# A change to a kernel

A Trainium2 kernel in raw Bass. Each change is traced through the code before it is run; then its result is given, and at the end why.

## The inputs

The reference program's inputs, by name, type and shape:

~~~text
x: float32 [12500, 48]
src: int32 [200000]
dst: int32 [200000]
edge_attr_32: float32 [200000, 32]
edge_attr_48: float32 [200000, 48]
L0_gnn_W1: float32 [128, 128]
L0_gnn_b1: float32 [128]
L0_gnn_W2: float32 [128, 48]
L0_gnn_b2: float32 [48]
L1_gnn_eps: float32 [1]
~~~

## The kernel

This version passes the check below. Parts that the changes do not touch are left out, as marked.

~~~python
from contextlib import ExitStack
import concourse.bass as bass
from concourse import mybir
F32 = mybir.dt.float32
F32R = mybir.dt.float32r
I32 = mybir.dt.int32
U32 = mybir.dt.uint32
ALU = mybir.AluOpType
ACT = mybir.ActivationFunctionType
AX = mybir.AxisListType
N = 12500
D = 48
DE = 32
H = 128
E = 200000
P = 128
TILES = 4
GE = P * TILES
UNROLL = 4
WIN = 48
GROUPS = -(-E // GE)
ITERS = -(-GROUPS // UNROLL)
LAST = GROUPS - 1 - (ITERS - 1) * UNROLL
SLOTS = ITERS * UNROLL
EPAD = SLOTS * GE
HALVES = SLOTS // 2
CHUNKS = 10
CN = N // CHUNKS
CB = 10
NP = CN // CB
PAIRS = SLOTS // 2
PARTS = 2
PICKS = 3
HB = CB // 2
PIECES = 2 * CHUNKS
EARLY = CHUNKS - 1
NORM_ITER = ITERS - 1 - 2 * EARLY
ACCW = P * ITERS
XROWS = N + 1
TROWS = -(-(XROWS + P) // P) * P
NORM_EPS = 1e-5
UNITS = [(m, c) for m in range(PICKS) for c in range(CHUNKS)]
SHARES = (UNITS[0:8], UNITS[8:15], UNITS[15:23], UNITS[23:30])
ROUND = 1.5 * 2 ** 23
FIRST = 4
SRC_AT = PIECES * HB * D - SLOTS * TILES
# ... lines 47 to 49 left out
def build(nc, x, xT, src_tiles, dst_tiles, dst_groups, e32, e48, w1, w2, b1, b2, eps, ident, iota, center, normed,
          src_rows, src_columns, places, earlier, spare, out):
    ctx = ExitStack()
    with ctx:
        def sb(name, shape, dt=F32):
            return ctx.enter_context(nc.sbuf_tensor(name, shape, dt))
        def pb(name, shape, dt=F32):
            return ctx.enter_context(nc.psum_tensor(name, shape, dt))
        def sem(name):
            return ctx.enter_context(nc.semaphore(name))
        def sems(name, n):
            return [sem(f"{name}{k}") for k in range(n)]
        x1_dram = nc.dram_tensor("x1_dram", (N, D), F32, kind="Internal").ap()
        table = [nc.dram_tensor(f"table{n}_dram", (TROWS, D), F32, kind="Internal").ap() for n in range(2)]
        ident_sb = sb("ident_sb", [P, P])
        iota_sb = sb("iota_sb", [P, WIN])
# ... lines 66 to 68 left out
        b1_sb = sb("b1_sb", [H, 1])
# ... lines 70 to 90 left out
        w_edge = sb("w_edge", [P, UNROLL, H])
        edgeT = sb("edgeT", [P, 2, GE])
        hT = sb("hT", [H, 2, GE])
# ... lines 94 to 96 left out
        at_place = sb("at_place", [NP, PICKS, CHUNKS, P], F32R)
# ... lines 98 to 100 left out
        picked = sb("picked", [P, D, CB])
        x1_parts = sb("x1_parts", [NP, CHUNKS, PARTS, CB * D], F32R)
        acc = sb("acc", [P, ACCW])
        zero_table = acc[:, 0:TROWS // P * D]
        dst_t = sb("dst_t", [P, SLOTS * TILES], I32)[:, :]
        staged = sb("staged", [D, CN])
        feats = sb("feats", [NP, PIECES, HB * D])
        resid_sb = sb("resid_sb", [P, PIECES * HB * D])
        resid = resid_sb[0:NP, :].rearrange("p (c n) -> p c n", c=PIECES)
# ... lines 110 to 128 left out
        ps_h = [pb(f"ps_h{k}", [H, GE]) for k in range(2)]
        ps_awin = pb("ps_a", [P, H])
        ps_a = ps_awin[0:WIN, :]
        ps_iota = ps_awin[:, 0:WIN]
# ... lines 133 to 161 left out
        N_CONST = 15
        def layer_sems(n):
            per_slot = {"edges": 2, "window": UNROLL, "rows": UNROLL}
            counts = ("onehot", "awin", "stat", "trans", "edgeT", "pre", "h", "msgp", "sum", "msg", "seg", "acc",
                      "parts", "zeroed", "column", "row", "places", "ten", "picked", "staged", "nodes",
                      "resid", "square", "var", "std", "rstd", "norm")
            return {**{w: sems(f"s{n}_{w}", k) for w, k in per_slot.items()}, **{w: sem(f"s{n}_{w}") for w in counts}}
        def general_sems(n):
            counts = ("zeroed", "table", "idx", "edges", "dst", "rows", "trans", "edgeT", "pre", "h", "msgp", "sum",
                      "msg", "row", "same", "merged", "addend", "added", "step")
            return {w: sem(f"g{n}_{w}") for w in counts}
        S0, S1 = layer_sems(0), layer_sems(1)
        G0, G1 = general_sems(0), general_sems(1)
        block = ctx.enter_context(nc.Block())
        def wait_group(eng, s, i, u, back=0):
            if isinstance(i, int) and UNROLL * i + u - back < 0:
                return
            eng.wait_ge(s, i * UNROLL + (u - back + 1))
        def wait_count(eng, s, h, per, n):
            if isinstance(h, int) and per * h + n <= 0:
                return
            eng.wait_ge(s, h * per + n)
        def peeled(eng, body, count):
            body(0)
            with eng.Fori(1, count) as i:
                body(i)
        def chunk_of(i):
            late = i - NORM_ITER
            return divmod(late, 2) if 0 <= late < 2 * EARLY else None
        def layer(body):
            for i in range(ITERS):
                body(i, chunk_of(i))
        def number(piece, after=0):
            return piece[0] * 2 + (piece[1] + after)
        def gathered(S, u):
            return TILES - 1 if S is S1 and u < PICKS else TILES
        def groups_of(i):
            return range(LAST + 1 if last_iteration(i) else UNROLL)
        def first_iteration(i):
            return isinstance(i, int) and i == 0
        def last_iteration(i):
            return isinstance(i, int) and i == ITERS - 1
        def first_group(i, u):
            return first_iteration(i) and u == 0
        def last_group(i, u):
            return last_iteration(i) and u == LAST
        def first_nodes(eng, held, name, i):
            fresh = [eng.alloc_register(f"{name}{i}_{u}") for u in range(UNROLL)]
            eng.load(fresh, base_row[0:1, i * UNROLL:(i + 1) * UNROLL])
            values = [eng.snap(r, donate=True).with_bounds(min_val=0, max_val=N - WIN) for r in fresh]
            for r in held:
                eng.free_register(r)
            held[:] = fresh
            return values
        def by_width(eng, general, windowed):
            eng.wait_ge(s_known, 2)
            wide_groups = eng.value_load(n_wide_i[0:1, 0:1], min_val=0, max_val=SLOTS)
            with eng.If(wide_groups > 0):
                general()
            with eng.Else():
                windowed()
        def one(t, piece):
            return t[:, bass.ds(number(piece), 1)]
        def nodes_in_psum(piece):
            bank = ps_t[0] if piece == (EARLY, 1) else ps_nodes
            return bank[0:NP, 0:HB * D].unsqueeze(1)
        def chunks_of(nodes):
            return nodes.rearrange("p (c h) n -> p c (h n)", h=2)
        def by_chunk(sums):
            return sums[0:D, 0:N].rearrange("d (c n) -> d c n", c=CHUNKS)
        def by_node(dram):
            return dram.rearrange("(c p k) f -> p c (k f)", c=CHUNKS, p=NP)
        def store_chunk(sp, n, c):
            S, dram, nodes, done = ((S0, x1_dram, feats, s_x1), (S1, out, resid, s_out))[n]
            sp.wait_ge(S["norm"], number((c, 1), 1))
            sp.dma_start(by_node(dram)[:, bass.ds(c, 1)], chunks_of(nodes)[:, bass.ds(c, 1)]).then_inc(done, 16)
        @block.sync
        def _(sp):
            def load_e32(done, half, slot):
                sp.dma_start(edge[:, slot:slot + 2, :, 2 * D:P].rearrange("p g t f -> p (g t) f"),
                             e32[bass.ds(half, 1), :, :].rearrange("a p (t f) -> (a p) t f", f=DE)).then_inc(done, 16)
            def load_e48(done, half, slot):
                sp.dma_start(e48_sb[:, slot:slot + 2, :, :].rearrange("p g t f -> p (g t f)"),
                             e48[bass.ds(half, 1), :, :].rearrange("a p n -> (a p) n")).then_inc(done, 16)
# ... lines 246 to 251 left out
            def loads0(i, c):
                starts = first_nodes(sp, held, "first", i)
                for u in groups_of(i):
                    if u % 2 == 0:
                        wait_group(sp, S0["trans"], i, u + 1, back=UNROLL)
                        load_e32(S0["edges"][u // 2], i * 2 + u // 2, u)
                    else:
                        wait_group(sp, S0["awin"], i, u, back=UNROLL)
                    sp.dma_start(x_win[:, u, :], xT[:, bass.ds(starts[u], WIN)]).then_inc(S0["window"][u], 16)
                if c is not None:
                    store_chunk(sp, 0, c)
            def loads1(i, c):
                for h in range(2):
                    wait_group(sp, S1["sum"], i, 2 * h + 1, back=UNROLL)
                    load_e48(S1["edges"][h], i * 2 + h, 2 * h)
                if first_iteration(i):
                    store_chunk(sp, 0, EARLY)
                if c is not None:
                    store_chunk(sp, 1, c)
            def loads_and_stores(loads):
                for i in range(1, ITERS):
                    stored = i - NORM_ITER - 2
                    loads(i, stored // 2 if stored >= 0 and stored % 2 == 0 else None)
            def windowed():
                loads0(0, None)
                loads_and_stores(loads0)
                sp.wait_ge(S0["trans"], GROUPS)
                loads1(0, None)
                loads_and_stores(loads1)
                store_chunk(sp, 1, EARLY)
                sp.wait_ge(s_x1, 16 * CHUNKS)
                sp.wait_ge(s_out, 16 * CHUNKS)
            def general_layer(G, n):
                def loads(h):
                    wait_count(sp, G["added"], h, 32 * TILES, 0)
                    sp.dma_start(idx[:, 0:2, :].rearrange("p g t -> p (g t)"),
                                 src_tiles[:, bass.ds(h * 2 * TILES, 2 * TILES)]).then_inc(G["idx"], 16)
                    (load_e48 if n else load_e32)(G["edges"], h, 0)
                sp.wait_ge(G["zeroed"], 1)
# ... lines 291 to 310 left out
            def gather(cols, rows_of, index, done):
                pool.indirect_dma_start(out=cols, out_offset=None, in_=rows_of,
                                        in_offset=bass.IndirectOffsetOnAxis(ap=index, axis=0)).then_inc(done, 16)
            def src_of(i, u, t):
                return src_all[:, (i * UNROLL + u) * TILES + t:(i * UNROLL + u) * TILES + t + 1]
            def gathers(S, rows_of, read, i):
                for u in groups_of(i):
                    wait_group(pool, S[read], i, u, back=UNROLL)
                    pool.sem_inc(s_passed, 1)
                    for t in range(gathered(S, u)):
                        gather(edge[:, u, t, D:2 * D], rows_of, src_of(i, u, t), S["rows"][u])
            pool.wait_ge(s_first_src, 16)
            gathers(S0, x, "trans", 0)
            def windowed():
                def others(S, rows_of, read):
                    for i in range(1, ITERS):
                        if S is S0 and i == FIRST:
                            pool.wait_ge(s_src, 16)
                        gathers(S, rows_of, read, i)
                others(S0, x, "trans")
                pool.wait_ge(s_x1, 16 * CHUNKS)
                gathers(S1, x1_dram, "sum", 0)
                others(S1, x1_dram, "sum")
# ... lines 334 to 351 left out
            def general():
                for u in range(UNROLL):
                    pool.wait_ge(S0["rows"][u], 16 * TILES)
                general_layer(G0, 0)
                pool.wait_ge(s_x1, 16 * CHUNKS)
                general_layer(G1, 1)
            by_width(pool, general, windowed)
        @block.scalar
        def _(act):
# ... lines 361 to 371 left out
            def squares(S, slot, centred):
                nc.scalar.activation(square[:, slot:slot + 1, :], centred, ACT.Square).then_inc(S["square"], 1)
            def deviations(S, c):
                act.wait_ge(S["var"], number(c, 1))
                nc.scalar.activation(one(std, c), one(var, c), ACT.Sqrt, bias=norm_eps[0:NP, :], scale=1.0 / D).then_inc(S["std"], 1)
            def squares_of_sums(n, S, c):
                act.wait_ge(S["resid" if n else "nodes"], number(c, 1))
                squares(S, c[1], one(resid, c) if n else nodes_in_psum(c))
            def norm_steps_after(n, S, i, c, u):
                if c is not None and c[1] == 0 and u == 0:
                    act.wait_ge(S["acc"], i * UNROLL)
                    nc.scalar.activation(staged[:, :].unsqueeze(1), by_chunk(acc)[:, bass.ds(c[0], 1), :],
                                         ACT.Copy).then_inc(S["staged"], 1)
            def steps0(i, c):
                for u in groups_of(i):
                    wait_group(act, S0["trans"], i, u)
                    nc.scalar.activation(edgeT[:, u % 2, :], ps_t[u % 2][:, :], ACT.Copy).then_inc(S0["edgeT"], 1)
                    if c is not None and u == 2:
                        squares_of_sums(0, S0, c)
                    if c is not None and u == 3:
                        deviations(S0, c)
                    wait_group(act, S0["awin"], i, u)
                    nc.scalar.activation(w_edge[0:WIN, u, :], ps_a[:, :], ACT.Copy).then_inc(S0["stat"], 1)
                    wait_group(act, S0["pre"], i, u)
                    nc.scalar.activation(hT[:, u % 2, :], ps_h[u % 2][:, :], ACT.Relu, bias=b1_sb[:, :]).then_inc(S0["h"], 1)
                    norm_steps_after(0, S0, i, c, u)
            def place_column(j, m):
                if j == 1:
                    act.wait_ge(S1["row"], m + 1)
                nc.scalar.activation(place_col[:, m:m + 1], col_place[:, bass.ds(j * UNROLL + m, 1)], ACT.Copy).then_inc(S1["column"], 1)
            def steps1(i, c):
                for u in groups_of(i):
                    if u > 0 and not last_iteration(i):
                        place_column(i + 2, u - 1)
                    if c is not None and u == 3:
                        squares_of_sums(1, S1, c)
                    wait_group(act, S1["sum"], i, u)
                    nc.scalar.activation(msg[:, u, :, :], pre1[:, u, :, :], ACT.Relu).then_inc(S1["msg"], 1)
                    norm_steps_after(1, S1, i, c, u)
                    if c is not None and u == 3:
                        deviations(S1, c)
            def windowed():
                for n, S, steps in ((0, S0, steps0), (1, S1, steps1)):
                    layer(steps)
                    if n == 0:
                        nc.scalar.activation(ps_iota, iota_sb[:, :], ACT.Copy).then_inc(s_iota, 1)
                    for h in range(2):
                        squares_of_sums(n, S, (EARLY, h))
                    for h in range(2):
                        deviations(S, (EARLY, h))
                    if n == 0:
                        for j in range(2):
                            for m in range(PICKS):
                                place_column(j, m)
            def norm(S):
                for m in range(PIECES + 1):
                    if m < PIECES:
                        if m >= 2:
                            act.wait_ge(S["var"], m - 1)
                        act.wait_ge(S["resid"], m + 1)
                        squares(S, m % 2, one(resid, divmod(m, 2)))
                    if m >= 1:
                        deviations(S, divmod(m - 1, 2))
            def general_steps0(h):
                for u in range(2):
                    wait_count(act, G0["trans"], h, 2, u + 1)
                    nc.scalar.activation(edgeT[:, 0, :], ps_t[0][:, :], ACT.Copy).then_inc(G0["edgeT"], 1)
                    wait_count(act, G0["pre"], h, 2, u + 1)
                    nc.scalar.activation(hT[:, 0, :], ps_h[0][:, :], ACT.Relu, bias=b1_sb[:, :]).then_inc(G0["h"], 1)
            def general_steps1(h):
                for u in range(2):
                    wait_count(act, G1["sum"], h, 2, u + 1)
                    nc.scalar.activation(msg[:, 0, :, :], pre1[:, 0, :, :], ACT.Relu).then_inc(G1["msg"], 1)
            def general():
                peeled(act, general_steps0, HALVES)
                norm(S0)
                peeled(act, general_steps1, HALVES)
                norm(S1)
# ... lines 450 to 454 left out
        def _(pe):
# ... lines 456 to 463 left out
            def sum_messages(S, i, u, back):
                v = (u - back) % UNROLL
                sums = ps_s[v % 2 if S is S1 else 0]
                if S is S1:
                    wait_group(pe, S["acc"], i, u, back=back + 2)
                wait_group(pe, S["msg"], i, u, back=back)
                for t in range(TILES):
                    last = nc.tensor.matmul(sums, lhsT=msg[:, v, t, :], rhs=edge[:, v, t, 0:WIN],
                                            start=(t == 0), stop=(t == TILES - 1))
                last.then_inc(S["seg"], 1)
            def output_layer(i, u, back):
                v = (u - back) % UNROLL
                wait_group(pe, S0["h"], i, u, back=back)
                for t in range(TILES):
                    last = nc.tensor.matmul(ps_m[:, t, :], lhsT=hT[:, v % 2, t * P:(t + 1) * P], rhs=w2_sb[:, :],
                                            start=True, stop=True)
                last.then_inc(S0["msgp"], 1)
            def steps0(i, c):
                for u in groups_of(i):
                    if u % 2 == 0:
                        pe.wait_ge(S0["edges"][u // 2], i * 16 + 16)
                    wait_group(pe, S0["onehot"], i, u)
                    pe.wait_ge(S0["rows"][u], i * (16 * TILES) + 16 * TILES)
                    for t in range(TILES):
                        last = nc.tensor.transpose(ps_t[u % 2][:, t * P:(t + 1) * P], edge[:, u, t, :], ident_sb[:, :])
                    last.then_inc(S0["trans"], 1)
                    pe.wait_ge(S0["window"][u], i * 16 + 16)
                    nc.tensor.matmul(ps_a[:, :], lhsT=x_win[:, u, :], rhs=w1_dst[:, :], start=True, stop=True).then_inc(S0["awin"], 1)
                    if not first_group(i, u):
                        output_layer(i, u, 1)
                    wait_group(pe, S0["stat"], i, u)
                    nc.tensor.matmul(ps_h[u % 2][:, :], lhsT=w_edge[:, u, :], rhs=edgeT[:, u % 2, :], start=True, stop=True).then_inc(S0["pre"], 1)
                    if not first_group(i, u):
                        sum_messages(S0, i, u, 1)
                    if c is not None and u == 1:
                        pe.wait_ge(S0["staged"], c[0] + 1)
                        to_nodes(S0, staged[:, :], c)
            def sum_last_messages(i, u):
                if not first_group(i, u):
                    sum_messages(S1, i, u, 1)
            def steps1(i, c):
                for u in groups_of(i):
                    sum_last_messages(i, u)
                    if not last_iteration(i):
                        if u > 0:
                            place_row(i + 2, u - 1)
                        pick_rows(i + 1, SHARES[u])
                    if c is not None and u == 1:
                        pe.wait_ge(S1["staged"], c[0] + 1)
                        to_nodes(S1, staged[:, :], c)
            def place_row(j, m):
                if not isinstance(j, int) or j * PICKS + m >= 2:
                    pe.wait_ge(S1["places"], j * PICKS + (0, -1, 1)[m])
                pe.wait_ge(S1["column"], j * PICKS + (m + 1))
                nc.tensor.transpose(ps_place[m % 2], place_col[:, m:m + 1].to_broadcast([P, NP]), ident_sb[:, :]).then_inc(S1["row"], 1)
            def pick_rows(j, units):
                for m, c in units:
                    if c == 0 and j == 0:
                        pe.wait_ge(S1["places"], j * PICKS + (m + 1))
                    for part in range(PARTS):
                        last = nc.tensor.matmul(ps_picked[m], lhsT=at_place[:, m, c, :], rhs=x1_parts[:, c, part, :],
                                                start=(c == 0 and part == 0), stop=(c == CHUNKS - 1 and part == PARTS - 1))
                    if c == CHUNKS - 1:
                        last.then_inc(S1["ten"], 1)
            def to_nodes(S, sums, c):
                for k in range(HB):
                    first = c[1] * HB + k
                    last = nc.tensor.matmul(nodes_in_psum(c)[:, 0, k * D:(k + 1) * D], lhsT=sums[:, first:first + (NP - 1) * CB + 1:CB],
                                            rhs=center_sb[:, :], start=True, stop=True)
                last.then_inc(S["nodes"], 1)
            def last_to_nodes(S):
                pe.wait_ge(S["acc"], GROUPS)
                for h in range(2):
                    to_nodes(S, acc[0:D, EARLY * CN:N], (EARLY, h))
            def windowed():
                layer(steps0)
                output_layer(ITERS - 1, LAST + 1, 1)
                sum_messages(S0, ITERS - 1, LAST + 1, 1)
                last_to_nodes(S0)
                for m in range(PICKS):
                    place_row(0, m)
                pe.wait_ge(S0["parts"], PARTS * PIECES)
                pick_rows(0, UNITS[0:10])
                place_row(1, 0)
                pick_rows(0, UNITS[10:20])
                place_row(1, 1)
                pick_rows(0, UNITS[20:30])
                place_row(1, 2)
                layer(steps1)
                sum_last_messages(ITERS - 1, LAST + 1)
                last_to_nodes(S1)
            def merge_tiles(G, h, u):
                for t in range(TILES):
                    n = u * TILES + t
                    wait_count(pe, G["dst"], h, 2, u + 1)
                    wait_count(pe, G["same"], h, 2 * TILES, n)
                    nc.tensor.transpose(ps_row, dst_f[:, t:t + 1].to_broadcast([P, P]), ident_sb[:, :]).then_inc(G["row"], 1)
                    wait_count(pe, G["addend"], h, 2 * TILES, n)
                    wait_count(pe, G["msg"], h, 2, u + 1)
                    wait_count(pe, G["same"], h, 2 * TILES, n + 1)
                    nc.tensor.matmul(ps_merged, lhsT=same[:, :], rhs=msg[:, 0, t, :], start=True, stop=True).then_inc(G["merged"], 1)
# ... lines 565 to 572 left out
                    nc.tensor.matmul(ps_h[0][:, :], lhsT=w_full[:, :], rhs=edgeT[:, 0, :], start=True, stop=True).then_inc(G0["pre"], 1)
# ... lines 574 to 578 left out
            def general_steps1(h):
                for u in range(2):
                    merge_tiles(G1, h, u)
            def general():
                pe.wait_ge(s_known, 2)
                peeled(pe, general_steps0, HALVES)
                peeled(pe, general_steps1, HALVES)
            by_width(pe, general, windowed)
        @block.vector
        def _(dve):
            def linked(s):
                count = [0]
                def link(ins):
                    count[0] += 1
                    ins.then_inc(s, 1)
                    dve.wait_ge(s, count[0])
                return link
# ... lines 596 to 631 left out
            def onehots(S, i, u, numbers):
                nc.vector.tensor_tensor(edge[:, (u + 1) % UNROLL, :, 0:WIN], numbers.unsqueeze(1).to_broadcast([P, TILES, WIN]),
                                        rel[:, bass.ds(i * UNROLL + (u + 1), 1), :].rearrange("p g t -> p (g t)").unsqueeze(2)
                                        .to_broadcast([P, TILES, WIN]), ALU.is_equal).then_inc(S["onehot"], 1)
            starts, held = [], []
            def accumulate(S, i, u, back):
                if (u - back) % UNROLL == 0:
                    starts[:] = first_nodes(dve, held, S["acc"].name, i + (u - back) // UNROLL)
                first = starts[(u - back) % UNROLL]
                if S is S1:
                    wait_group(dve, S["acc"], i, u, back=back + 1)
                wait_group(dve, S["seg"], i, u, back=back)
                nc.vector.tensor_tensor(acc[0:D, bass.ds(first, WIN)], acc[0:D, bass.ds(first, WIN)],
                                        ps_s[(u - back) % 2 if S is S1 else 0], ALU.add).then_inc(S["acc"], 1)
            def add_b2(done, slot):
                nc.vector.tensor_tensor(msg[:, slot, :, :], ps_m[:, :, :], b2_sb[:, :].unsqueeze(1).to_broadcast([P, TILES, D]),
                                        ALU.add).then_inc(done, 1)
            def offset_messages(i, u, back):
                wait_group(dve, S0["msgp"], i, u, back=back)
                add_b2(S0["msg"], (u - back) % UNROLL)
            def zero_sums(read, c, pieces=1):
                dve.wait_ge(read, c * pieces + pieces)
                nc.vector.tensor_copy(by_chunk(acc)[:, bass.ds(c, 1), :], zeros[:, :].unsqueeze(1).to_broadcast([D, 1, CN])).then_inc(S0["zeroed"], 1)
            def steps0(i, c):
                for u in groups_of(i):
                    if c is not None and c[1] == 1 and u == 0:
                        zero_sums(S0["staged"], c[0])
                    if not last_group(i, u):
                        onehots(S0, i, u, iota_sb[:, :])
                    if not first_group(i, u):
                        offset_messages(i, u, 1)
                    norm_steps(S0, c, u, in_psum, feats)
                    if not first_group(i, u):
                        accumulate(S0, i, u, 1)
            def find_places(j, m):
                dve.wait_ge(S1["row"], j * PICKS + (m + 1))
                nc.vector.tensor_tensor(at_place[:, m, :, :], ps_place[m % 2].unsqueeze(1).to_broadcast([NP, CHUNKS, P]),
                                        places_sb[:, :].unsqueeze(2).to_broadcast([NP, CHUNKS, P]), ALU.is_equal).then_inc(S1["places"], 1)
            def select_rows(j, m):
                dve.wait_ge(S1["ten"], j * PICKS + (m + 1))
                if not isinstance(j, int) or j + m > 0:
                    dve.wait_ge(S1["picked"], j * (2 * PICKS) + 2 * m)
                nc.vector.scalar_tensor_tensor(picked[:, :, :].rearrange("p f k -> p k f"),
                                               iota_sb[:, 0:CB].unsqueeze(2).to_broadcast([P, CB, D]),
                                               col_rest[:, bass.ds(j * UNROLL + m, 1)], ps_picked[m].rearrange("p (k f) -> p k f", f=D),
                                               ALU.is_equal, ALU.mult).then_inc(S1["picked"], 1)
                dve.wait_ge(S1["picked"], j * (2 * PICKS) + (2 * m + 1))
                nc.vector.tensor_reduce(edge[:, m, TILES - 1, D:2 * D], picked[:, :, :], AX.X, ALU.add).then_inc(S1["picked"], 1)
            def accumulate_late(i, u):
                if not (first_iteration(i) and u < 2):
                    accumulate(S1, i, u, 2)
            def steps1(i, c):
                for u in groups_of(i):
                    if u % 2 == 0:
                        dve.wait_ge(S1["picked"], i * (2 * PICKS) + (4 if u == 0 else 6))
                        dve.wait_ge(S1["edges"][u // 2], i * 16 + 16)
                    dve.wait_ge(S1["rows"][u], i * (16 * gathered(S1, u)) + 16 * gathered(S1, u))
                    nc.vector.tensor_tensor(pre1[:, u, :, :], edge[:, u, :, D:2 * D], e48_sb[:, u, :, :], ALU.add).then_inc(S1["sum"], 1)
                    if not last_group(i, u):
                        onehots(S1, i, u, ps_iota)
                    accumulate_late(i, u)
                    if u == 0:
                        select_rows(i, 2)
                    if u == 0 and not last_iteration(i):
                        find_places(i + 1, 2)
                    if u >= 2 and not last_iteration(i):
                        select_rows(i + 1, u - 2)
                        find_places(i + 2, u - 2)
                    norm_steps(S1, c, u, in_resid, resid)
            def as_nodes(t):
                return t.rearrange("p c (k f) -> p (c k) f", f=D)
            def flat(t):
                return t.rearrange("p c k -> p (c k)")
            def over_features(t):
                return flat(t).unsqueeze(2).to_broadcast([NP, HB, D])
            def add_residual(S, c):
                dve.wait_ge(S["nodes"], number(c, 1))
                nc.vector.scalar_tensor_tensor(one(resid, c), one(feats, c), res_scale[0:NP, :], nodes_in_psum(c),
                                               ALU.mult, ALU.add).then_inc(S["resid"], 1)
            def sum_squares(S, c):
                dve.wait_ge(S["square"], number(c, 1))
                nc.vector.tensor_reduce(flat(one(var, c)), as_nodes(square[:, c[1]:c[1] + 1, :]), AX.X, ALU.add).then_inc(S["var"], 1)
            def divide(S, c, centred, nodes):
                dve.wait_ge(S["std"], number(c, 1))
                nc.vector.reciprocal(one(rstd, c), one(std, c)).then_inc(S["rstd"], 1)
                dve.wait_ge(S["rstd"], number(c, 1))
                nc.vector.tensor_tensor(as_nodes(one(nodes, c)), centred, over_features(one(rstd, c)), ALU.mult).then_inc(S["norm"], 1)
            def in_psum(c):
                return as_nodes(nodes_in_psum(c))
            def in_resid(c):
                return as_nodes(one(resid, c))
            def split(c):
                x1, done = one(feats, c), S0["parts"]
                part = [x1_parts[:, bass.ds(c[0], 1), a, c[1] * HB * D:(c[1] + 1) * HB * D] for a in range(PARTS)]
                dve.wait_ge(S0["norm"], number(c, 1))
                nc.vector.tensor_scalar(part[0], x1, 0.0, None, ALU.add).then_inc(done, 1)
                dve.wait_ge(done, number(c) * PARTS + 1)
                nc.vector.tensor_tensor(part[1], x1, part[0].bitcast(F32), ALU.subtract).then_inc(done, 1)
            def norm_steps(S, c, u, centred, nodes):
                if c is not None and u == 2 and S is S1:
                    add_residual(S, c)
                if c is not None and u == (2 if S is S0 else 3):
                    sum_squares(S, c)
                if c is not None and u == 3:
                    divide(S, c, centred(c), nodes)
                    if nodes is feats:
                        split(c)
            def windowed():
                onehots(S0, 0, -1, iota_sb[:, :])
                dve.wait_ge(s_xT, 16)
                layer(steps0)
                offset_messages(ITERS - 1, LAST + 1, 1)
                accumulate(S0, ITERS - 1, LAST + 1, 1)
                dve.wait_ge(s_iota, 1)
                onehots(S1, 0, -1, ps_iota)
                for h in range(2):
                    sum_squares(S0, (EARLY, h))
                for h in range(2):
                    divide(S0, (EARLY, h), in_psum((EARLY, h)), feats)
                find_places(0, 0)
                for h in range(2):
                    split((EARLY, h))
                find_places(0, 1)
                find_places(0, 2)
                zero_sums(S0["nodes"], EARLY, 2)
                for m in range(2):
                    select_rows(0, m)
                    find_places(1, m)
                dve.wait_ge(S0["zeroed"], CHUNKS)
                layer(steps1)
                for u in (LAST + 1, LAST + 2):
                    accumulate_late(ITERS - 1, u)
                dve.wait_ge(S1["ten"], PICKS * ITERS)
                dve.wait_ge(S1["places"], PICKS * ITERS + 2)
                for h in range(2):
                    add_residual(S1, (EARLY, h))
                for h in range(2):
                    sum_squares(S1, (EARLY, h))
                for h in range(2):
                    divide(S1, (EARLY, h), in_resid((EARLY, h)), resid)
# ... lines 772 to 775 left out
                    def step(ins):
                        count[0] += 1
                        ins.then_inc(G["step"], 1)
                        wait_count(dve, G["step"], h, per_half[0], count[0])
# ... lines 780 to 814 left out
                    nc.vector.tensor_tensor(as_nodes(r), as_nodes(r), over_features(m), ALU.subtract).then_inc(S["resid"], 1)
# ... lines 816 to 825 left out
            def general():
                link = linked(s_general)
                dve.wait_ge(s_x, 16)
                dve.wait_ge(s_xT, 16)
                general_layer(G0, S0, 0, link)
                dve.wait_ge(s_x1, 16 * CHUNKS)
                general_layer(G1, S1, 1, link)
            by_width(dve, general, windowed)
def kernel(**inputs):
# ... lines 835 to 839 left out
    def padded_rows(a, rows, fill):
        out = np.full((rows,) + a.shape[1:], fill, a.dtype)
        out[:a.shape[0]] = a
        return out
    def by_halves(a):
        f = a.shape[1]
        a = padded_rows(a, EPAD, 0).reshape(HALVES, 2, P, TILES * f)
        return np.ascontiguousarray(a.transpose(0, 2, 1, 3)).reshape(HALVES, P, 2 * TILES * f)
    def by_tiles(a, fill):
        a = padded_rows(a, EPAD, fill).reshape(SLOTS, P, TILES)
        return np.ascontiguousarray(a.transpose(1, 0, 2)).reshape(P, SLOTS * TILES)
    picked_src = np.ascontiguousarray(by_tiles(src, 0).reshape(P, PAIRS, 2, TILES)[:, :, 1, TILES - 1])
    arrays = {
# ... lines 853 to 865 left out
        "iota": np.tile(np.arange(WIN, dtype=np.float32), (P, 1)),
# ... lines 867 to 875 left out
    args = [nc.dram_tensor(k, a.shape, mybir.dt.from_np(a.dtype), kind="ExternalInput").ap() for k, a in arrays.items()]
    out = nc.dram_tensor("out", (N, D), F32, kind="ExternalOutput").ap()
# ... lines 878 to 880 left out
~~~

## The check

Each version is built for the chip and then run in the instruction-level simulator with its race detector on. The run must end, and the outputs must be finite and agree with the reference within bounds. A version can fail by a data race, a semaphore race, a deadlock, NaN or inf, wrong values, a read of memory that it has not written, or a refusal by the build. The simulator fills memory that was never written with NaN and refuses most reads of bytes that still belong to an earlier tile. The race detector takes semaphore waits and drains, with what follows from them, as order. Queue order serves between TensorE's matmuls and transposes, except in the row-tile case below; on another engine it does not order a compute instruction's write after an earlier compute instruction's read, whatever the distance. It also counts as data races, when nothing orders them, two engines on one PSUM bank and 32-partition quadrant, reads included; two matmuls from different row tiles of one tiling mode into one bank and quadrant; and two Pool instructions in which different Q7 cores both read or both write the same 16 partitions, the cores being counted from each operand's start partition. A wait on an engine's compute instruction covers its earlier compute instructions. Most reads of SBUF or PSUM bytes last written under another tensor's name are refused, padding included.

## Change 1, to the kernel above

~~~diff
--- before.py
+++ after.py
@@ -174,7 +174,7 @@
         G0, G1 = general_sems(0), general_sems(1)
         block = ctx.enter_context(nc.Block())
         def wait_group(eng, s, i, u, back=0):
-            if isinstance(i, int) and UNROLL * i + u - back < 0:
+            if UNROLL * i + u - back < 0:
                 return
             eng.wait_ge(s, i * UNROLL + (u - back + 1))
         def wait_count(eng, s, h, per, n):
@@ -188,9 +188,14 @@
         def chunk_of(i):
             late = i - NORM_ITER
             return divmod(late, 2) if 0 <= late < 2 * EARLY else None
-        def layer(body):
-            for i in range(ITERS):
-                body(i, chunk_of(i))
+        def layer(body, tail):
+            for g in range(GROUPS + tail):
+                i, u = divmod(g, UNROLL)
+                body(i, u, chunk_of(i), chunk_of(i - 1))
+        def picks_to(j, m):
+            return j * PICKS + m + 1
+        def is_group(i, u):
+            return 0 <= i * UNROLL + u < GROUPS
         def number(piece, after=0):
             return piece[0] * 2 + (piece[1] + after)
         def gathered(S, u):
@@ -270,14 +275,16 @@
                     store_chunk(sp, 1, c)
             def loads_and_stores(loads):
                 for i in range(1, ITERS):
-                    stored = i - NORM_ITER - 2
+                    stored = i - NORM_ITER - 3
                     loads(i, stored // 2 if stored >= 0 and stored % 2 == 0 else None)
             def windowed():
                 loads0(0, None)
                 loads_and_stores(loads0)
+                store_chunk(sp, 0, EARLY - 1)
                 sp.wait_ge(S0["trans"], GROUPS)
                 loads1(0, None)
                 loads_and_stores(loads1)
+                store_chunk(sp, 1, EARLY - 1)
                 store_chunk(sp, 1, EARLY)
                 sp.wait_ge(s_x1, 16 * CHUNKS)
                 sp.wait_ge(s_out, 16 * CHUNKS)
@@ -377,42 +384,45 @@
             def squares_of_sums(n, S, c):
                 act.wait_ge(S["resid" if n else "nodes"], number(c, 1))
                 squares(S, c[1], one(resid, c) if n else nodes_in_psum(c))
-            def norm_steps_after(n, S, i, c, u):
-                if c is not None and c[1] == 0 and u == 0:
-                    act.wait_ge(S["acc"], i * UNROLL)
-                    nc.scalar.activation(staged[:, :].unsqueeze(1), by_chunk(acc)[:, bass.ds(c[0], 1), :],
-                                         ACT.Copy).then_inc(S["staged"], 1)
-            def steps0(i, c):
-                for u in groups_of(i):
+            def stage(S, i, c):
+                act.wait_ge(S["acc"], i * UNROLL)
+                nc.scalar.activation(staged[:, :].unsqueeze(1), by_chunk(acc)[:, bass.ds(c, 1), :], ACT.Copy).then_inc(S["staged"], 1)
+            def steps0(i, u, c, before):
+                if is_group(i, u):
                     wait_group(act, S0["trans"], i, u)
                     nc.scalar.activation(edgeT[:, u % 2, :], ps_t[u % 2][:, :], ACT.Copy).then_inc(S0["edgeT"], 1)
-                    if c is not None and u == 2:
-                        squares_of_sums(0, S0, c)
-                    if c is not None and u == 3:
-                        deviations(S0, c)
                     wait_group(act, S0["awin"], i, u)
                     nc.scalar.activation(w_edge[0:WIN, u, :], ps_a[:, :], ACT.Copy).then_inc(S0["stat"], 1)
-                    wait_group(act, S0["pre"], i, u)
-                    nc.scalar.activation(hT[:, u % 2, :], ps_h[u % 2][:, :], ACT.Relu, bias=b1_sb[:, :]).then_inc(S0["h"], 1)
-                    norm_steps_after(0, S0, i, c, u)
+                if before is not None and u == 1:
+                    squares_of_sums(0, S0, before)
+                if before is not None and u == 2:
+                    deviations(S0, before)
+                if is_group(i, u - 1):
+                    v = (u - 1) % UNROLL
+                    wait_group(act, S0["pre"], i, u, back=1)
+                    nc.scalar.activation(hT[:, v % 2, :], ps_h[v % 2][:, :], ACT.Relu, bias=b1_sb[:, :]).then_inc(S0["h"], 1)
+                if c is not None and c[1] == 0 and u == 3:
+                    stage(S0, i, c[0])
             def place_column(j, m):
                 if j == 1:
                     act.wait_ge(S1["row"], m + 1)
                 nc.scalar.activation(place_col[:, m:m + 1], col_place[:, bass.ds(j * UNROLL + m, 1)], ACT.Copy).then_inc(S1["column"], 1)
-            def steps1(i, c):
-                for u in groups_of(i):
-                    if u > 0 and not last_iteration(i):
-                        place_column(i + 2, u - 1)
-                    if c is not None and u == 3:
-                        squares_of_sums(1, S1, c)
+            def steps1(i, u, c, before):
+                j, m = (i + 1 + u // 2, (u + 2) % UNROLL)
+                if m < PICKS and j < ITERS:
+                    place_column(j, m)
+                if before is not None and u == 1:
+                    squares_of_sums(1, S1, before)
+                if is_group(i, u):
                     wait_group(act, S1["sum"], i, u)
                     nc.scalar.activation(msg[:, u, :, :], pre1[:, u, :, :], ACT.Relu).then_inc(S1["msg"], 1)
-                    norm_steps_after(1, S1, i, c, u)
-                    if c is not None and u == 3:
-                        deviations(S1, c)
+                if c is not None and c[1] == 0 and u == 2:
+                    stage(S1, i, c[0])
+                if before is not None and u == 2:
+                    deviations(S1, before)
             def windowed():
-                for n, S, steps in ((0, S0, steps0), (1, S1, steps1)):
-                    layer(steps)
+                for n, S, steps, tail in ((0, S0, steps0, 1), (1, S1, steps1, 0)):
+                    layer(steps, tail)
                     if n == 0:
                         nc.scalar.activation(ps_iota, iota_sb[:, :], ACT.Copy).then_inc(s_iota, 1)
                     for h in range(2):
@@ -420,9 +430,10 @@
                     for h in range(2):
                         deviations(S, (EARLY, h))
                     if n == 0:
-                        for j in range(2):
-                            for m in range(PICKS):
-                                place_column(j, m)
+                        for m in range(PICKS):
+                            place_column(0, m)
+                        for m in range(PICKS - 1):
+                            place_column(1, m)
             def norm(S):
                 for m in range(PIECES + 1):
                     if m < PIECES:
@@ -478,8 +489,8 @@
                     last = nc.tensor.matmul(ps_m[:, t, :], lhsT=hT[:, v % 2, t * P:(t + 1) * P], rhs=w2_sb[:, :],
                                             start=True, stop=True)
                 last.then_inc(S0["msgp"], 1)
-            def steps0(i, c):
-                for u in groups_of(i):
+            def steps0(i, u, c, before):
+                if is_group(i, u):
                     if u % 2 == 0:
                         pe.wait_ge(S0["edges"][u // 2], i * 16 + 16)
                     wait_group(pe, S0["onehot"], i, u)
@@ -487,39 +498,47 @@
                     for t in range(TILES):
                         last = nc.tensor.transpose(ps_t[u % 2][:, t * P:(t + 1) * P], edge[:, u, t, :], ident_sb[:, :])
                     last.then_inc(S0["trans"], 1)
+                    wait_group(pe, S0["stat"], i, u, back=1)
                     pe.wait_ge(S0["window"][u], i * 16 + 16)
                     nc.tensor.matmul(ps_a[:, :], lhsT=x_win[:, u, :], rhs=w1_dst[:, :], start=True, stop=True).then_inc(S0["awin"], 1)
-                    if not first_group(i, u):
-                        output_layer(i, u, 1)
-                    wait_group(pe, S0["stat"], i, u)
-                    nc.tensor.matmul(ps_h[u % 2][:, :], lhsT=w_edge[:, u, :], rhs=edgeT[:, u % 2, :], start=True, stop=True).then_inc(S0["pre"], 1)
-                    if not first_group(i, u):
-                        sum_messages(S0, i, u, 1)
-                    if c is not None and u == 1:
-                        pe.wait_ge(S0["staged"], c[0] + 1)
-                        to_nodes(S0, staged[:, :], c)
+                if is_group(i, u - 3):
+                    sum_messages(S0, i, u, 3)
+                if is_group(i, u - 2):
+                    output_layer(i, u, 2)
+                if is_group(i, u - 1):
+                    v = (u - 1) % UNROLL
+                    wait_group(pe, S0["stat"], i, u, back=1)
+                    nc.tensor.matmul(ps_h[v % 2][:, :], lhsT=w_edge[:, v, :], rhs=edgeT[:, v % 2, :], start=True, stop=True).then_inc(S0["pre"], 1)
+                if before is not None and u == 0:
+                    pe.wait_ge(S0["staged"], before[0] + 1)
+                    if before != (0, 0):
+                        pe.wait_ge(S0["norm"], number(before))
+                    to_nodes(S0, staged[:, :], before)
             def sum_last_messages(i, u):
-                if not first_group(i, u):
+                if is_group(i, u - 1):
                     sum_messages(S1, i, u, 1)
-            def steps1(i, c):
-                for u in groups_of(i):
-                    sum_last_messages(i, u)
-                    if not last_iteration(i):
-                        if u > 0:
-                            place_row(i + 2, u - 1)
+            def steps1(i, u, c, before):
+                sum_last_messages(i, u)
+                if is_group(i, u):
+                    j, m = (i + 1 + u // 2, (u + 2) % UNROLL)
+                    if m < PICKS and j < ITERS:
+                        place_row(j, m)
+                    if i + 1 < ITERS:
                         pick_rows(i + 1, SHARES[u])
-                    if c is not None and u == 1:
-                        pe.wait_ge(S1["staged"], c[0] + 1)
-                        to_nodes(S1, staged[:, :], c)
+                if c is not None and u == 3:
+                    pe.wait_ge(S1["staged"], c[0] + 1)
+                    to_nodes(S1, staged[:, :], c)
             def place_row(j, m):
-                if not isinstance(j, int) or j * PICKS + m >= 2:
-                    pe.wait_ge(S1["places"], j * PICKS + (0, -1, 1)[m])
-                pe.wait_ge(S1["column"], j * PICKS + (m + 1))
+                if m == 2:
+                    pe.wait_ge(S1["places"], picks_to(j, 0))
+                elif j > 0:
+                    pe.wait_ge(S1["places"], picks_to(j - 1, 2 if m == 0 else 1))
+                pe.wait_ge(S1["column"], picks_to(j, m))
                 nc.tensor.transpose(ps_place[m % 2], place_col[:, m:m + 1].to_broadcast([P, NP]), ident_sb[:, :]).then_inc(S1["row"], 1)
             def pick_rows(j, units):
                 for m, c in units:
-                    if c == 0 and j == 0:
-                        pe.wait_ge(S1["places"], j * PICKS + (m + 1))
+                    if c == 0 and (j == 0 or m == 1):
+                        pe.wait_ge(S1["places"], picks_to(j, m))
                     for part in range(PARTS):
                         last = nc.tensor.matmul(ps_picked[m], lhsT=at_place[:, m, c, :], rhs=x1_parts[:, c, part, :],
                                                 start=(c == 0 and part == 0), stop=(c == CHUNKS - 1 and part == PARTS - 1))
@@ -536,9 +555,7 @@
                 for h in range(2):
                     to_nodes(S, acc[0:D, EARLY * CN:N], (EARLY, h))
             def windowed():
-                layer(steps0)
-                output_layer(ITERS - 1, LAST + 1, 1)
-                sum_messages(S0, ITERS - 1, LAST + 1, 1)
+                layer(steps0, 3)
                 last_to_nodes(S0)
                 for m in range(PICKS):
                     place_row(0, m)
@@ -548,9 +565,7 @@
                 pick_rows(0, UNITS[10:20])
                 place_row(1, 1)
                 pick_rows(0, UNITS[20:30])
-                place_row(1, 2)
-                layer(steps1)
-                sum_last_messages(ITERS - 1, LAST + 1)
+                layer(steps1, 1)
                 last_to_nodes(S1)
             def merge_tiles(G, h, u):
                 for t in range(TILES):
@@ -652,52 +667,57 @@
             def zero_sums(read, c, pieces=1):
                 dve.wait_ge(read, c * pieces + pieces)
                 nc.vector.tensor_copy(by_chunk(acc)[:, bass.ds(c, 1), :], zeros[:, :].unsqueeze(1).to_broadcast([D, 1, CN])).then_inc(S0["zeroed"], 1)
-            def steps0(i, c):
-                for u in groups_of(i):
-                    if c is not None and c[1] == 1 and u == 0:
-                        zero_sums(S0["staged"], c[0])
-                    if not last_group(i, u):
-                        onehots(S0, i, u, iota_sb[:, :])
-                    if not first_group(i, u):
-                        offset_messages(i, u, 1)
-                    norm_steps(S0, c, u, in_psum, feats)
-                    if not first_group(i, u):
-                        accumulate(S0, i, u, 1)
+            def steps0(i, u, c, before):
+                if is_group(i, u - 3):
+                    accumulate(S0, i, u, 3)
+                if is_group(i, u + 1):
+                    onehots(S0, i, u, iota_sb[:, :])
+                if is_group(i, u - 2):
+                    offset_messages(i, u, 2)
+                if c is not None and c[1] == 1 and u == 3:
+                    zero_sums(S0["staged"], c[0])
+                if before is not None and u == 1:
+                    sum_squares(S0, before)
+                if before is not None and u == 3:
+                    divide(S0, before, in_psum(before), feats)
+                    split(before)
             def find_places(j, m):
-                dve.wait_ge(S1["row"], j * PICKS + (m + 1))
+                dve.wait_ge(S1["row"], picks_to(j, m))
                 nc.vector.tensor_tensor(at_place[:, m, :, :], ps_place[m % 2].unsqueeze(1).to_broadcast([NP, CHUNKS, P]),
                                         places_sb[:, :].unsqueeze(2).to_broadcast([NP, CHUNKS, P]), ALU.is_equal).then_inc(S1["places"], 1)
             def select_rows(j, m):
-                dve.wait_ge(S1["ten"], j * PICKS + (m + 1))
-                if not isinstance(j, int) or j + m > 0:
-                    dve.wait_ge(S1["picked"], j * (2 * PICKS) + 2 * m)
+                dve.wait_ge(S1["ten"], picks_to(j, m))
+                if j + m > 0:
+                    dve.wait_ge(S1["picked"], 2 * picks_to(j, m) - 2)
                 nc.vector.scalar_tensor_tensor(picked[:, :, :].rearrange("p f k -> p k f"),
                                                iota_sb[:, 0:CB].unsqueeze(2).to_broadcast([P, CB, D]),
                                                col_rest[:, bass.ds(j * UNROLL + m, 1)], ps_picked[m].rearrange("p (k f) -> p k f", f=D),
                                                ALU.is_equal, ALU.mult).then_inc(S1["picked"], 1)
-                dve.wait_ge(S1["picked"], j * (2 * PICKS) + (2 * m + 1))
+                dve.wait_ge(S1["picked"], 2 * picks_to(j, m) - 1)
                 nc.vector.tensor_reduce(edge[:, m, TILES - 1, D:2 * D], picked[:, :, :], AX.X, ALU.add).then_inc(S1["picked"], 1)
-            def accumulate_late(i, u):
-                if not (first_iteration(i) and u < 2):
-                    accumulate(S1, i, u, 2)
-            def steps1(i, c):
-                for u in groups_of(i):
+            def steps1(i, u, c, before):
+                if is_group(i, u):
+                    if u < PICKS:
+                        dve.wait_ge(S1["picked"], 2 * picks_to(i, u))
                     if u % 2 == 0:
-                        dve.wait_ge(S1["picked"], i * (2 * PICKS) + (4 if u == 0 else 6))
                         dve.wait_ge(S1["edges"][u // 2], i * 16 + 16)
                     dve.wait_ge(S1["rows"][u], i * (16 * gathered(S1, u)) + 16 * gathered(S1, u))
                     nc.vector.tensor_tensor(pre1[:, u, :, :], edge[:, u, :, D:2 * D], e48_sb[:, u, :, :], ALU.add).then_inc(S1["sum"], 1)
-                    if not last_group(i, u):
-                        onehots(S1, i, u, ps_iota)
-                    accumulate_late(i, u)
-                    if u == 0:
-                        select_rows(i, 2)
-                    if u == 0 and not last_iteration(i):
-                        find_places(i + 1, 2)
-                    if u >= 2 and not last_iteration(i):
-                        select_rows(i + 1, u - 2)
-                        find_places(i + 2, u - 2)
-                    norm_steps(S1, c, u, in_resid, resid)
+                if is_group(i, u + 1):
+                    onehots(S1, i, u, ps_iota)
+                if is_group(i, u - 2):
+                    accumulate(S1, i, u, 2)
+                j, m = i + (u + 1) // UNROLL, (u + 1) % UNROLL
+                if m < PICKS and is_group(j, m):
+                    select_rows(j, m)
+                    if j + 1 < ITERS:
+                        find_places(j + 1, m)
+                if before is not None and u == 0:
+                    add_residual(S1, before)
+                if before is not None and u == 2:
+                    sum_squares(S1, before)
+                if before is not None and u == 3:
+                    divide(S1, before, in_resid(before), resid)
             def as_nodes(t):
                 return t.rearrange("p c (k f) -> p (c k) f", f=D)
             def flat(t):
@@ -727,21 +747,10 @@
                 nc.vector.tensor_scalar(part[0], x1, 0.0, None, ALU.add).then_inc(done, 1)
                 dve.wait_ge(done, number(c) * PARTS + 1)
                 nc.vector.tensor_tensor(part[1], x1, part[0].bitcast(F32), ALU.subtract).then_inc(done, 1)
-            def norm_steps(S, c, u, centred, nodes):
-                if c is not None and u == 2 and S is S1:
-                    add_residual(S, c)
-                if c is not None and u == (2 if S is S0 else 3):
-                    sum_squares(S, c)
-                if c is not None and u == 3:
-                    divide(S, c, centred(c), nodes)
-                    if nodes is feats:
-                        split(c)
             def windowed():
                 onehots(S0, 0, -1, iota_sb[:, :])
                 dve.wait_ge(s_xT, 16)
-                layer(steps0)
-                offset_messages(ITERS - 1, LAST + 1, 1)
-                accumulate(S0, ITERS - 1, LAST + 1, 1)
+                layer(steps0, 3)
                 dve.wait_ge(s_iota, 1)
                 onehots(S1, 0, -1, ps_iota)
                 for h in range(2):
@@ -754,15 +763,12 @@
                 find_places(0, 1)
                 find_places(0, 2)
                 zero_sums(S0["nodes"], EARLY, 2)
-                for m in range(2):
-                    select_rows(0, m)
-                    find_places(1, m)
+                select_rows(0, 0)
+                find_places(1, 0)
                 dve.wait_ge(S0["zeroed"], CHUNKS)
-                layer(steps1)
-                for u in (LAST + 1, LAST + 2):
-                    accumulate_late(ITERS - 1, u)
+                layer(steps1, 2)
                 dve.wait_ge(S1["ten"], PICKS * ITERS)
-                dve.wait_ge(S1["places"], PICKS * ITERS + 2)
+                dve.wait_ge(S1["places"], PICKS * ITERS)
                 for h in range(2):
                     add_residual(S1, (EARLY, h))
                 for h in range(2):
~~~

### Trace

1. The diff, in order.
- `wait_group`: drops the `isinstance` guard; only Python ints are printed as callers.
- `layer(body, tail)`: runs one group g at a time, GROUPS+tail trips, passing `chunk_of(i)` and `chunk_of(i-1)`. `picks_to` and `is_group` are new.
- sync: `stored = i - NORM_ITER - 3`, plus `store_chunk(…, EARLY - 1)` per layer (s_x1, s_out, norm).
- scalar: hT for g-1 moves to step g, staging moves to u==3 (layer 0) and u==2 (layer 1), norm steps are keyed on `before`, and place_column mapping changes and stops at ITERS.
- tensor: layer 0 is skewed: ps_a for g, ps_s for g-3, ps_m for g-2, ps_h for g-1. Layer 1 gets new place_row and pick_rows conditions.
- vector: accumulate g-3, offset g-2; select_rows/find_places re-timed (picked, at_place, ps_picked, ps_place). The final places wait drops to PICKS*ITERS.

2. Constants: GROUPS=391, ITERS=98, LAST=2, NORM_ITER=79. Pieces run over i=79..96. With tail 3, g reaches 393 (i=98, u=1): ps_s handles 390 there, ps_m handles 390 at g=392, ps_h at g=391. Scalar tail 1 gives hT for 390 at g=391. Layer 1: tensor tail 1 sums 390 at g=391, vector tail 2 accumulates 390 at g=392. `before`=(8,1) lives at i=97; its divide at u==3 is g=391, inside both vector ranges. No group or piece is lost.

3. Layer 0 PSUM reuse at a middle step g.
- ps_t[g%2] was read for g-2; the preceding step waited stat for g-2, which follows that edgeT copy.
- ps_a: `wait_group(pe, S0["stat"], i, u, back=1)` covers the reader of g-1.
- ps_s[0]: sum g-3 waits msg g-3, issued in vector step g-1 after accumulate g-4.
- ps_m: output g-2 follows the wait on msg g-3, the last reader.
- ps_h: output g-2 waited h g-2, which covers h g-3, the reader of that bank.
All five reuses are ordered by semaphores.

4. Layer 0 SBUF. Does onehots at vector step g overwrite slot (g+1)%4 while sum g-3 reads it? `accumulate(S0, i, u, 3)` comes first and waits seg g-3. g=3 accumulates group 0, then writes slot 0 for group 4. hT[g%2] is written after pre g, tensor step g+1, beyond output g-2. edgeT[g%2] is written after trans g, beyond pre g-2. Successive adds into acc are linked through seg and msg. Accumulate takes fresh starts at u=3, with (3-3)//4=0, so register groups match.

5. Layer 0 norm. Staging at (79,3) waits acc≥316; vector step (79,2) delivers group 315, so it is reachable. to_nodes at (80,0) waits staged≥1; at (81,0) it waits norm≥1, supplied by divide at (80,3). The staged rewrite at (81,3) follows trans for that group, beyond to_nodes at (81,0). Squares (u=1), var (u=1), std (u=2), divide (u=3) form a chain with no cycle.

6. Stores: i=82 stores chunk 0, needing norm≥2 from (81,3); loads for 82 are issued before that wait. i=96 stores chunk 7, chunk 8 follows the loop, and chunk 9 has its own call. The count is complete.

7. Layer 1 column order: upfront (0,0),(0,1),(0,2),(1,0),(1,1), then per i: (i+1,2),(i+2,0),(i+2,1). That matches `picks_to`. Is place_col[:,m] overwritten early? (1,2) waits row≥3. (2,0) at scalar (0,2) follows the wait on sum(0,1), after find_places(1,0), which waited row≥4. (2,1) at (0,3) follows sum(0,2), past find_places(1,1). The column reuse is covered.

8. Layer 1 picks: what orders each first read of `at_place[:, m]`? `if c == 0 and (j == 0 or m == 1)` waits only for m=1 once j≥1.
- m=0, step (i,0): place_row(i+1,2) just before waits places ≥ picks_to(i+1,0). Covered for all j≤97.
- m=1, step (i,1): explicit wait.
- m=2: SHARES[2]=UNITS[15:23] holds (1,5..9) and (2,0..2). At (i,2) the cover is place_row(i+2,0), which waits `picks_to(j - 1, 2)`, i.e. (i+1,2). Middle trip i=50: place_row(52,0) waits places≥156, exactly find_places(51,2). Good.

9. The last producing trip is i=96, u=2: j=98, so `m < PICKS and j < ITERS` is false and place_row is skipped. `i + 1 < ITERS` is 97<98, so pick_rows(97, SHARES[2]) still runs, reading at_place[:,2] and writing ps_picked[2] with no places wait. The needed value would be picks_to(97,2)=294.

10. Does another wait cover it? Vector step (96,1) issues in this order: sum(96,1), onehots, accumulate of (95,3), select_rows(96,2), find_places(97,2). Tensor step (96,2) waits acc for (95,3) and msg for (96,1). The first precedes select_rows; the second rests on sum(96,1), earlier still. The step (96,1) wait is places≥picks_to(97,1)=293, issued in vector step (96,0). None reaches select_rows(96,2) or find_places(97,2).

11. Consequences: the matmul for (2,0) reads at_place[:,2] unordered with the is_equal write. It also writes ps_picked[2] unordered with the vector read in select_rows(96,2). The Trainium skill's PSUM page makes a tensor write against a vector read on one bank and quadrant a collision, with no arbitration by hardware. The old code ran place_row(98,0) here, whose places wait closed both.

12. Could it hang first? Tensor (i,2) waits places(i+1,2) from vector (i,1), which needs ten(i,2) from tensor (i-1,3) and row(i+1,2) from tensor (i,0): no cycle. Layer 1 ps_nodes: to_nodes at (i,3) follows the wait on acc for (i,0), made at vector (i,2), after add_residual at (i,0). The edge-slot reduce for (i+1,0) follows ten, beyond msg(i,0). The full declarations of ps_s, ps_place and ps_picked are left out; the conflict above is on ps_picked[2] and at_place themselves and needs no guess about sharing.

13. Weighing: every wait and count examined closes except the m=2 pick at i=96, where the missing order holds on every schedule even if timing happens to be kind. Nothing earlier was found to stop the run. The forecast is a data race between tensor and vector engines on at_place[:,2] and ps_picked[2].

Verdict before the run: it fails with a data race (chance of passing: 4 in 100).

### Result

The version failed with a data race.

~~~text
RaceCondition: Single-core race (core 0)
READ(at_place) without proper synchronization with prior op WRITE(at_place) which is DVE instruction #3401, but this READ is only synchronized with DVE instructions through #3398.
Prior Instruction I-46967 : DVE TensorTensor wait:S[s1_row]>=294 out=[dt.float32r@at_place_set+2560:[[3840, 125], [1, 1280]]] in=[dt.float32@ps_t1_set:[[512, 125], [0, 10], [1, 128]], dt.float32@places_sb_set:[[10, 125], [1, 10], [0, 128]]] op=AluOpType.is_equal  update:S[s1_places]++1
Current Instruction I-35016 :  PE Matmult out=[dt.float32@ps_t0_set:[[512, 128], [1, 480]]] in=[dt.float32r@x1_parts_set:[[9600, 125], [1, 480]], dt.float32r@at_place_set+2560:[[3840, 125], [1, 128]]] start_tensor_calc=True stop_tensor_calc=False tile_size=(128, 128) tile_position=(0, 0) 
~~~

## Trying a fix

Steps 9 and 10 found it: `at_place_set+2560` is the m=2 slice, `s1_row` at least 294 marks DVE #3401 as find_places(97,2), and the Matmult's order reaches only #3398. The repair must wait for places 294 before unit (2,0); `pick_rows` is the reader.

~~~diff
--- before.py
+++ after.py
@@ -538,5 +538,5 @@
             def pick_rows(j, units):
                 for m, c in units:
-                    if c == 0 and (j == 0 or m == 1):
+                    if c == 0 and (j == 0 or m > 0):
                         pe.wait_ge(S1["places"], picks_to(j, m))
                     for part in range(PARTS):
~~~

At (96,2) the tensor engine now waits for 294 places, so it follows both find_places(97,2) and the earlier select_rows(96,2). That closes the reads of `at_place` and the reuse of `ps_picked[2]`. The producer needs only the row from tensor step (96,0) and the ten from (95,3), so no cycle appears. On earlier trips the wait repeats the one in `place_row`. The remaining risk is a second fault in left-out bank assignments that this race hid. Chance of passing: 86 in 100.

The patched version passed the check.

The run confirms that the wait cures the race and brings no deadlock; the patched version was not run on a chip. Trips before i=96 already waited for the same count, so the new wait adds order only at i=96. A wait for `picks_to(i + 1, 2)` before `pick_rows` at u=2 in the tensor engine's `steps1` would serve too. "The producer needs only the row" is false: vector step (96,1) also waits for edge rows, and for `seg` of (95,3) from tensor step (96,0).

## Why change 1 failed

The rule, from the message and the Trainium skill's architecture page, is that engines are ordered only by semaphores. In the passing kernel, `place_row(98, 0)` at (96,1) supplied that order, because it waited for 98*3+0 = 294 places before the m=2 picks.

A chip could read a stale one-hot. By the skill's PSUM page, a matmul write overlapping the vector read of that bank would also be a collision. Neither was run.

The trace in hindsight. The forecast was right, by the right cause. Steps 9 and 10 decided it, and they hold.

Step 11 is false in one detail: "The old code ran place_row(98,0) here". The old `place_row(i + 2, u - 1)` ran it at u=1, step (96,1), one group earlier than the pick of (2,0); its wait did close both conflicts.

Step 11's second conflict, on `ps_picked[2]`, is not named by the message; the new wait covers it as well. Step 12's finding of no deadlock agrees with the patched version passing.

To carry over. When a loop bound newly skips a step at the tail, list the waits inside that step and check whether work still running on that trip, here the m=2 pick for the last iteration, relied on them.
